# A change to a kernel

A Trainium2 kernel in raw Bass. Each change is traced through the code before it is run; then its result is given, and at the end why.

## The inputs

From the reference program:

~~~python
kernel_name = 'mk_seq_preln_d1_jaxref_r8_c0f7f3'
~~~

The reference program's inputs, by name, type and shape:

~~~text
L0_attn_x: float32 [4, 512, 128]
L0_attn_W_rvk: float32 [384, 128]
L0_attn_W_out: float32 [128, 128]
L0_attn_time_decay: float32 [128]
L0_attn_time_first: float32 [128]
L0_ffn_Wqkv: float32 [6, 128, 3072]
L0_ffn_q_scale: float32 [6, 64]
L0_ffn_k_scale: float32 [6, 64]
L0_ffn_Wo: float32 [6, 1024, 128]
L0_ffn_ln_g: float32 [6, 128]
L0_ffn_ln_b: float32 [6, 128]
L0_ffn_W1: float32 [6, 128, 682]
L0_ffn_b1: float32 [6, 682]
L0_ffn_W2: float32 [6, 341, 128]
L0_ffn_b2: float32 [6, 128]
~~~

## The kernel

This version passes the check below. Parts that the changes do not touch are left out, as marked.

~~~python
from contextlib import ExitStack
import numpy as np
import concourse.bass as bass
from concourse import mybir
F32 = mybir.dt.float32
F32R = mybir.dt.float32r
BF16 = mybir.dt.bfloat16
I32 = mybir.dt.int32
ALU = mybir.AluOpType
ACT = mybir.ActivationFunctionType
AX = mybir.AxisListType
P = 128
BATCH, SEQ = 4, 512
DEPTH, HEADS, DH, WINDOW = 6, 16, 64, 32
INNER = HEADS * DH
NBLK = SEQ // P
NWIN = P // WINDOW
ITEMS = DEPTH * BATCH
BLOCKS = ITEMS * NBLK
CHUNK = 512
# ... lines 21 to 26 left out
HID = [P, P, DIM_INNER - 2 * P]
NHID = len(HID)
# ... lines 29 to 32 left out
def shape_constants():
    ident = np.eye(P, dtype=np.float32)
# ... lines 35 to 58 left out
    return {"ident": ident, "center": center, "rot": rot,
            "mask": np.ascontiguousarray(mask.astype(np.float32))}
def need(eng, sem, value, most=None):
    value = value if most is None else min(value, most)
    if value > 0:
        eng.wait_ge(sem, value)
# ... lines 65 to 72 left out
class SplitWeights:
# ... lines 74 to 86 left out
    def split(self, pool, layer, c):
        n = self.slot(layer, c)
        pool.wait_ge(self.raw_loaded[c % 2], 16 * (W_CHUNKS // 2) * layer + 16 * (c // 2 + 1))
        pool.tensor_scalar(self.hi[:, n, :], self.raw[:, c % 2, :], 1.0, 0.0, ALU.mult, ALU.add).then_inc(self.hi_ready, 1)
# ... lines 91 to 115 left out
def build(nc, x, w_rvk, w_out, time_decay, time_first, w_qkv, q_scale, k_scale, w_o, ln_g, ln_b,
          w_1, b_1, w_2, b_2, ident_in, center_in, rot_in, mask_in, out):
    x_res_dram = nc.dram_tensor("x_res_scratch", (P, BATCH, SEQ), F32, kind="Internal").ap()
    with ExitStack() as whole:
# ... lines 120 to 123 left out
        bank = [whole.enter_context(nc.psum_tensor(f"bank{i}", [P, 512], F32)) for i in range(6)]
        wide = whole.enter_context(nc.psum_tensor("wide", [P, 2, 512], F32))
        bank += [wide[:, 0, :], wide[:, 1, :]]
        ident = sb("ident", [P, P])
# ... lines 128 to 130 left out
        vecs = sb("vecs", [P, 2 * NHID + 3, DEPTH])
        B1_UP, B1_GATE, B2, LN_G, LN_B = 0, NHID, 2 * NHID, 2 * NHID + 1, 2 * NHID + 2
# ... lines 133 to 138 left out
        time_mixing(nc, weights, w_qkv, bank, x, w_rvk, w_out, time_decay, time_first, q_scale, k_scale,
                    ln_g, ln_b, b_1, b_2, ident_in, center_in, rot_in, mask_in, ident, center,
                    mean_col, x_state, vecs, qk_rows, rot, mask_bf, ident_bf, x_res_dram, late)
        transformer(nc, bank, wide, weights, w_qkv, q_scale, k_scale, w_o, w_1, w_2, ident, center, mean_col, x_state, vecs,
                    qk_rows, rot, mask_bf, ident_bf, (B1_UP, B1_GATE, B2, LN_G, LN_B), x_res_dram, out, late)
def time_mixing(nc, weights, w_qkv, bank, x, w_rvk, w_out, time_decay, time_first, q_scale, k_scale,
                ln_g, ln_b, b_1, b_2, ident_in, center_in, rot_in, mask_in, ident, center,
                mean_col, x_state, vecs, qk_rows, rot, mask_bf, ident_bf, x_res_dram, late):
    N_TABLE_LOADS = 2 + 2 * 3
    N_VEC = DEPTH * (2 * NHID + 3)
    with ExitStack() as ctx:
# ... lines 150 to 176 left out
        xn_ready, xt_ready, xt_evac, k_ready, v_ready, r_ready, k_evac, v_evac, er_ready = (
            sem(s) for s in ("xn_ready", "xt_ready", "xt_evac", "k_ready", "v_ready", "r_ready", "k_evac", "v_evac", "er_ready"))
# ... lines 179 to 197 left out
        def _(sp):
# ... lines 199 to 202 left out
            sp.dma_start(ident[:], ident_in).then_inc(loaded_w, 16)
# ... lines 204 to 216 left out
            for c, src in ((2 * NHID, b_2), (2 * NHID + 1, ln_g), (2 * NHID + 2, ln_b)):
                sp.dma_start(vec_rows[DEPTH * c:DEPTH * (c + 1), :], src).then_inc(loaded_v, 16)
            for part in range(2):
                for j in range(NHID):
                    lo, c = part * DIM_INNER + j * P, part * NHID + j
# ... lines 222 to 233 left out
        def _(pool):
            seq = Chain(pool, pool_seq)
            def newton(b):
# ... lines 237 to 240 left out
                for n in range(3):
                    seq(pool.tensor_tensor(s, v_, y, ALU.mult))
                    seq(pool.tensor_tensor(s, s, y, ALU.mult))
                    seq(pool.tensor_scalar(s, s, -0.5, 1.5, ALU.mult, ALU.add))
# ... lines 245 to 247 left out
            def numerator(b):
# ... lines 249 to 258 left out
                pool.tensor_tensor(num[:], f1a[:], f2v[:], ALU.add).then_inc(num_ready, 1)
# ... lines 260 to 268 left out
        def _(dve):
            seq = Chain(dve, dve_seq)
            def root(v_, y, s, w, signal=None):
                seq(dve.tensor_scalar(y.bitcast(I32), v_.bitcast(I32), -0.5, float(0x5F3759DF), ALU.mult, ALU.add))
                seq(dve.tensor_tensor(s, v_, y, ALU.mult))
                seq(dve.tensor_tensor(w, s, y, ALU.mult))
                seq(dve.scalar_tensor_tensor(s, w, -10.0 / 3.0, w, ALU.add, ALU.mult))
                seq(dve.scalar_tensor_tensor(y, s, 5.0, y, ALU.add, ALU.mult))
                seq(dve.tensor_tensor(s, v_, y, ALU.mult))
                seq(dve.scalar_tensor_tensor(w, s, -27.0 / 1024.0, y, ALU.mult, ALU.mult))
                last = dve.scalar_tensor_tensor(y, w, 9.0 / 16.0, y, ALU.add, ALU.mult)
# ... lines 280 to 292 left out
            def spread(lo, hi):
                seq(dve.tensor_scalar(var[:, lo:hi], mv[:, lo:hi, 1], EPS, None, ALU.add))
                root(var[:, lo:hi], rstd[:, lo:hi], root_s[:, lo:hi], root_w[:, lo:hi])
            def layer_norm(b):
                if not real(b):
                    return
                for j in range(b * NBLK, (b + 1) * NBLK):
                    dve.tensor_scalar(xn[:, j, :], x_nat[:, j, :], mv[:, j, 0:1],
                                      rstd[:, j:j + 1], ALU.subtract, ALU.mult).then_inc(xn_ready, 1)
            def scan_maximum(b):
# ... lines 303 to 306 left out
                dve.tensor_tensor_scan(pp[:, p, 1:], w_neg[:].to_broadcast([P, SEQ]), k_s[:, p],
                                       NEG_BIG, ALU.add, ALU.max).then_inc(pp_ready, 1)
                dve.wait_ge(pp_ready, b + 1)
                need(dve, e1_ready, b - 1)
                dve.scalar_tensor_tensor(xd[:, p], pp[:, p, 0:SEQ], w_neg[:], k_s[:, p], ALU.add,
                                         ALU.subtract).then_inc(xd_ready, 1)
                need(dve, f1_ready, b - 1)
                dve.scalar_tensor_tensor(yd[:, p], k_s[:, p], first[:], pp[:, p, 0:SEQ], ALU.add,
                                         ALU.subtract).then_inc(yd_ready, 1)
            def scan_state(b):
# ... lines 317 to 322 left out
                dve.tensor_tensor_scan(bb[:, p, 1:], e1[:, p], e2[:, p], 0.0, ALU.mult, ALU.add).then_inc(bb_ready, 1)
                dve.wait_ge(e2v_ready, b + 1)
                dve.tensor_tensor_scan(aa[:, p, 1:], e1[:, p], e2v[:], 0.0, ALU.mult, ALU.add).then_inc(aa_ready, 1)
            def weigh_output(b):
# ... lines 327 to 332 left out
                dve.tensor_tensor(den[:], f1b[:], f2[:, p], ALU.add).then_inc(den_ready, 1)
                dve.wait_ge(er_ready, b + 1)
                dve.wait_ge(den_ready, b + 1)
                dve.scalar_tensor_tensor(den[:], er[:, p], 1.0, den[:], ALU.add, ALU.mult).then_inc(den2_ready, 1)
# ... lines 337 to 343 left out
            def residual(b):
# ... lines 345 to 351 left out
                dve.tensor_tensor(x_res[:, p], bank[5][:], x_t[:, b], ALU.add).then_inc(res_ready, 1)
            def seed(b):
# ... lines 354 to 358 left out
                seq(dve.tensor_scalar(var2[:, p], bank[7][:, 0:NBLK], EPS, None, ALU.add))
                dve.tensor_scalar(rstd2[:, p].bitcast(I32), var2[:, p].bitcast(I32), -0.5, float(0x5F3759DF),
                                  ALU.mult, ALU.add).then_inc(seeded, 1)
# ... lines 362 to 397 left out
        def _(act):
            def take_x(b):
# ... lines 400 to 403 left out
                act.copy(xn_t[:, b % 2], bank[0][:]).then_inc(xt_evac, 1)
                act.wait_ge(xt_ready, 2 * b + 2)
                act.copy(x_turned(b), bank[1][:]).then_inc(xt_evac, 1)
            def take_k(b):
# ... lines 408 to 411 left out
                act.copy(k_s[:, b % 2], bank[2][:]).then_inc(k_evac, 1)
            def take_vr(b):
# ... lines 414 to 418 left out
                act.copy(v_s[:, b % 2], bank[3][:]).then_inc(v_evac, 1)
# ... lines 420 to 444 left out
            def take_centred(b):
# ... lines 446 to 451 left out
                act.copy(xc[:, p], bank[6][:]).then_inc(cen_evac, 1)
# ... lines 453 to 455 left out
            act.copy(w_rvk_t[:].rearrange("p j c -> p (j c)"), bank[7][:, 0:3 * P]).then_inc(w_t_evac, 1)
# ... lines 457 to 464 left out
            act.copy(w_out_t, bank[7][:, 3 * P:4 * P]).then_inc(w_t_evac, 1)
            act.copy(ident_bf[:], ident[:]).then_inc(bf_ready, 1)
            act.wait_ge(loaded_t, 16 * N_TABLE_LOADS)
            act.copy(mask_bf[:].rearrange("p a c -> p (a c)"), mask_f[:].rearrange("p a c -> p (a c)")).then_inc(bf_ready, 1)
# ... lines 469 to 475 left out
            act.copy(vecs[:].rearrange("p c l -> p (c l)"), bank[1][:, 0:N_VEC]).then_inc(v_copied, 1)
# ... lines 477 to 479 left out
        def _(pe):
            def turn_x(b):
                if not real(b):
                    return
                pe.wait_ge(xn_ready, 4 * b + 4)
                need(pe, xt_evac, 2 * b - 1)
                for j in range(NBLK):
                    mm = pe.transpose(bank[0][:, j * P:(j + 1) * P], xn[:, b * NBLK + j, :], ident[:])
                mm.then_inc(xt_ready, 1)
                pe.wait_ge(loaded_x[b], 16)
                need(pe, xt_evac, 2 * b)
                for j in range(NBLK):
                    mm = pe.transpose(bank[1][:, j * P:(j + 1) * P], x_nat[:, b * NBLK + j, :], ident[:])
                mm.then_inc(xt_ready, 1)
# ... lines 494 to 503 left out
            def centre(b):
# ... lines 505 to 512 left out
                for j in range(NBLK):
                    mm = pe.matmul(bank[7][:, j:j + 1], xsq[:, p, j * P:(j + 1) * P], mean_col[:], start=True, stop=True)
                mm.then_inc(st_ready, 1)
# ... lines 516 to 521 left out
            def widen(b):
# ... lines 523 to 525 left out
                for j in range(NBLK):
                    mm = pe.transpose(bank[7][:, j * P:(j + 1) * P],
                                      rstd2[:, b % 2, j:j + 1].to_broadcast([P, P]), ident[:])
                mm.then_inc(bc_ready, 1)
            pe.wait_ge(loaded_w, 32)
            for j in range(3):
                mm = pe.transpose(bank[7][:, j * P:(j + 1) * P], w_rvk_nat[:, j, :], ident[:])
            mm.then_inc(w_t_ready, 1)
# ... lines 534 to 539 left out
            pe.transpose(bank[7][:, 3 * P:4 * P], w_out_nat[:], ident[:]).then_inc(w_t_ready, 1)
# ... lines 541 to 548 left out
            pe.wait_ge(loaded_v, 16 * (3 + 2 * NHID))
            pe.transpose(bank[1][:, 0:N_VEC], vec_rows[:], ident[0:N_VEC, 0:N_VEC]).then_inc(v_turned, 1)
def transformer(nc, bank, wide, weights, w_qkv, q_scale, k_scale, w_o, w_1, w_2, ident, center, mean_col, x_state, vecs, qk_rows,
                rot, mask_bf, ident_bf, vec_at, x_res_dram, out, late):
    B1_UP, B1_GATE, B2, LN_G, LN_B = vec_at
    V0, Q0, Q1, K0, K1, V1 = range(6)
    QK_OF = {Q0: 0, Q1: 1, K0: 2, K1: 3}
    TAIL_STEPS = 10
    STEPS = BLOCKS + TAIL_STEPS
# ... lines 558 to 563 stand in the diff
        def sb(name, shape, dt=F32):
            return ctx.enter_context(nc.sbuf_tensor(name, shape, dt))
        def sem(name):
            return ctx.enter_context(nc.semaphore(name))
        def sems(name, n):
            return [sem(f"{name}{i}") for i in range(n)]
        xs = sb("xs", [P, SEQ])
        xs_hi, xs_lo = sb("xs_hi", [P, SEQ], F32R), sb("xs_lo", [P, SEQ], F32R)
        w_hi, w_lo, tables = weights.hi, weights.lo, weights.tables
        qk = sb("qk", [P, 2, QK_CHUNKS, CHUNK])
        qk_sin = sb("qk_sin", [P, SINES, CHUNK])
        squares = sb("squares", [P, 2, CHUNK])
# ... lines 576 to 580 left out
        probs = sb("probs", [P, 2, 2, 512])
# ... lines 582 to 587 left out
        w_2_s = sb("w_2_s", [P, NHID, P])
        w_1_hi, w_1_lo = sb("w_1_hi", [P, 2 * NHID, P], F32R), sb("w_1_lo", [P, 2 * NHID, P], F32R)
        xn_hi, xn_lo = sb("xn_hi", [P, SEQ], F32R), sb("xn_lo", [P, SEQ], F32R)
        x1, xs2, hidden = sb("x1", [P, 2, SEQ]), sb("xs2", [P, SEQ]), sb("hidden", [P, NHID, SEQ])
        xc = xn = sb("xc_xn", [P, SEQ])
        xsq = gated = sb("xsq_gated", [P, SEQ])
        x_res, o_nat = weights.raw[:, 0, :], weights.raw[:, 1, :].rearrange("p (j c) -> p j c", c=P)
        x_res_loaded, x1_full, out_turned, out_taken = sem("x_res_loaded"), sem("x1_full"), sem("out_turned"), sem("out_taken")
        out_stored = sem("out_stored")
# ... lines 597 to 599 left out
        projected, qk_turned, scored, p_turned = sems("projected", 6), sems("qk_turned", 4), sem("scored"), sems("p_turned", 2)
        weighed, o_turned, wo_done = sems("weighed", 2), sems("o_turned", 2), sem("wo_done")
        centred, var_done, rstd_wide = sem("centred"), sem("var_done"), sem("rstd_wide")
        gate_ready, up_ready, y_ready = sem("gate_ready"), sem("up_ready"), sem("y_ready")
        rotated, summed, rooted = sems("rotated", 4), sems("summed", 4), sem("rooted")
        maxed, shifted, inverted, o_normed = sems("maxed", 2), sems("shifted", 2), sems("inverted", 2), sems("o_normed", 2)
        x1_done, var_taken, xn_scaled = sem("x1_done"), sem("var_taken"), sem("xn_scaled")
        hidden_ready, x2_done = sem("hidden_ready"), sem("x2_done")
        dve_seq, constants_ready = sem("dve_seq"), sem("constants_ready")
        v_taken, squared, qk_taken = sems("v_taken", 2), sems("squared", 4), sems("qk_taken", 4)
        exp_done, p_taken, o_taken = sems("exp_done", 2), sems("p_taken", 2), sems("o_taken", 2)
        xs_copied, xs2_ready, cen_taken = sem("xs_copied"), sem("xs2_ready"), sem("cen_taken")
        xn_ready, gelu_done = sem("xn_ready"), sem("gelu_done")
        added, normed, xs_ready = sems("added", 4), sems("normed", 4), sem("xs_ready")
        raw_used, tables_ready = weights.raw_used, weights.tables_ready
        def live(g):
            return 0 <= g < BLOCKS
        def real(item):
            return 0 <= item < ITEMS
        def layer_of(item):
            return item // BATCH
        def last(item):
            return ITEMS - BATCH <= item < ITEMS
# ... lines 623 to 633 stand in the diff
            return bank[c % 2]
        block = ctx.enter_context(nc.Block())
        @block.sync
        def _(sp):
            def move_v(g):
                if not live(g):
                    return
                item, t = divmod(g, NBLK)
                sp.wait_ge(v_taken[0], g + 1)
                sp.wait_ge(v_taken[1], g + 1)
# ... lines 644 to 658 left out
                    return
                b = m % BATCH
                need(sp, x1_full, b)
                sp.wait_ge(w_1_split, 4 * DEPTH)
                if b == BATCH - 1:
                    sp.wait_ge(late.stored[1], 32)
                sp.dma_start(x_res, x_res_dram[:, b, :]).then_inc(x_res_loaded, 16)
            def store(m):
                if not last(m):
# ... lines 668 to 674 stand in the diff
                need(sp, scored, 2 * (step - 1), 2 * BLOCKS)
            for step in range(STEPS):
                item, t = divmod(step, NBLK)
                layer = layer_of(item + 1)
                if step == 1:
                    sp.wait_ge(late.res_ready, BATCH)
                    sp.dma_start(x_res_dram[:, BATCH - 1, :], late.x_res).then_inc(late.stored[1], 16)
                if item % BATCH == 0 and item < ITEMS and t == 2:
# ... lines 683 to 710 left out
            sp.wait_ge(out_stored, 16 * BATCH)
        @block.gpsimd
        def _(pool):
# ... lines 714 to 720 left out
            def add(g, c):
                if not live(g):
                    return
                pool.wait_ge(rotated[c], g + 1)
                pool.tensor_tensor(qk[:, g % 2, c, :], qk[:, g % 2, c, :], qk_sin[:, (QK_CHUNKS * g + c) % SINES, :], ALU.add).then_inc(added[c], 1)
# ... lines 726 to 733 left out
            def split_xn(m):
# ... lines 735 to 737 left out
                pool.tensor_tensor(xn_lo[:], xn[:], xn_hi[:].bitcast(F32), ALU.subtract).then_inc(xn_ready, 1)
            def add_first_residual(m):
# ... lines 740 to 744 left out
                pool.tensor_tensor(x1[:, m % 2, :], x1[:, m % 2, :], x_res, ALU.add).then_inc(x1_full, 1)
            split_tokens(0, 0)
            split_tokens(0, 1)
            for step in range(STEPS):
# ... lines 749 to 753 left out
                def split_w_1(layer, part):
                    raw = weights.raw[:].rearrange("p a c -> p (a c)")[:, part * DIM_INNER:(part + 1) * DIM_INNER]
                    whole, j = (NHID - 1) * P, part * NHID
                    pieces = ((raw[:, 0:whole].rearrange("p (j c) -> p j c", c=P), slice(j, j + NHID - 1), slice(0, P)),
                              (raw[:, whole:].unsqueeze(1), slice(j + NHID - 1, j + NHID), slice(0, DIM_INNER - whole)))
                    pool.wait_ge(w_1_loaded, 16 * (layer + 1))
                    need(pool, up_ready, NHID * BATCH * layer)
                    for n, (src, tiles, cols) in enumerate(pieces):
                        count = 4 * layer + 2 * part + n + 1
                        pool.tensor_scalar(w_1_hi[:, tiles, cols], src, 1.0, 0.0, ALU.mult, ALU.add).then_inc(w_1_rounded, 1)
# ... lines 764 to 773 left out
                add(step - 1, 2)
                if opening:
                    split_weights(layer, K1)
                normalise(step - 1, 0)
                if item % BATCH == 1 and item < ITEMS and t >= 2:
                    split_w_1(layer, t - 2)
                if ending:
                    split_weights(layer + 1, Q1)
                add(step, 0)
# ... lines 783 to 791 stand in the diff
                    split_tokens(item + 1, 0)
                if t == 0 and item > 0:
                    split_tokens(item, 1)
                normalise(step - 1, 1)
                if t == 0:
                    add_first_residual(item - 2)
                add(step, 3)
                if middle and t == 0:
# ... lines 800 to 806 left out
        def _(dve):
# ... lines 808 to 810 left out
            for z in (w_1_hi, w_1_lo):
                for j in (NHID - 1, 2 * NHID - 1):
                    dve.tensor_scalar(z[:, j, HID[-1]:P], ident[:, HID[-1]:P], 0.0, 0.0, ALU.mult, ALU.add).then_inc(constants_ready, 1)
# ... lines 814 to 838 left out
            def sum_squares(g, c):
                if not live(g):
                    return
                dve.wait_ge(squared[c], g + 1)
                dve.tensor_reduce(norm2[:, c * HPC:(c + 1) * HPC],
                                  squares[:, c % 2, :].rearrange("p (h d) -> p h d", d=DH),
                                  AX.X, ALU.add).then_inc(summed[c], 1)
            def root(g):
# ... lines 847 to 853 left out
                if live(g):
                    for c in range(QK_CHUNKS):
                        dve.wait_ge(summed[c], g + 1)
# ... lines 857 to 862 left out
                seq(dve.tensor_scalar(y.bitcast(I32), x.bitcast(I32), -0.5, float(0x5F3759DF), ALU.mult, ALU.add))
                seq(dve.tensor_tensor(s, x, y, ALU.mult))
                seq(dve.tensor_tensor(w, s, y, ALU.mult))
                seq(dve.scalar_tensor_tensor(s, w, -10.0 / 3.0, w, ALU.add, ALU.mult))
                seq(dve.scalar_tensor_tensor(y, s, 5.0, y, ALU.add, ALU.mult))
                seq(dve.tensor_tensor(s, x, y, ALU.mult))
                seq(dve.scalar_tensor_tensor(w, s, -27.0 / 1024.0, y, ALU.mult, ALU.mult))
                dve.scalar_tensor_tensor(y, w, 9.0 / 16.0, y, ALU.add, ALU.mult).then_inc(rooted, 1)
# ... lines 871 to 876 left out
            def shift(g, r):
# ... lines 878 to 880 left out
                need(dve, p_turned[r], g - 1)
                dve.tensor_tensor(probs[:, g % 2, r, :].rearrange("p (s k) -> p s k", k=2 * WINDOW),
                                  bank[4 + r][:].rearrange("p (s k) -> p s k", k=2 * WINDOW),
                                  row_max[:, r, :].unsqueeze(2).to_broadcast([P, HPC, 2 * WINDOW]),
                                  ALU.subtract).then_inc(shifted[r], 1)
            def normalise(g, m):
# ... lines 887 to 893 left out
                dve.tensor_tensor(o[:, m, :, :, :], sums[:, :, :, 0:DH],
                                  row_sum[:, m, :, :].unsqueeze(3).to_broadcast([P, 2, 4, DH]),
                                  ALU.mult).then_inc(o_normed[m], 1)
            def residual(g):
# ... lines 898 to 902 left out
                dve.tensor_tensor(x1[:, item % 2, cols], bank[4][:, 0:P], batch_slot(item)[:, cols],
                                  ALU.add).then_inc(x1_done, 1)
            def late_residual():
                dve.wait_ge(late.o_ready, BATCH)
                dve.tensor_tensor(late.x_res, bank[5][:], late.x_t, ALU.add).then_inc(late.res_ready, 1)
            def late_var():
                dve.wait_ge(late.st_ready, BATCH)
                dve.tensor_scalar(norm2[:, NORMS:], bank[7][:, 0:NBLK], EPS, None, ALU.add).then_inc(late.seeded, 1)
# ... lines 911 to 914 left out
            def take_var(m):
# ... lines 916 to 918 left out
                dve.tensor_scalar(norm2[:, NORMS:], bank[4][:, 0:NBLK], EPS, None, ALU.add).then_inc(var_taken, 1)
            def scale_xn(m):
# ... lines 921 to 923 left out
                dve.wait_ge(cen_taken, 2 * (m + 1))
                need(dve, up_ready, NHID * m)
                dve.scalar_tensor_tensor(xn[:], xc[:], vecs[:, LN_G, layer_of(m):layer_of(m) + 1], bank[4][:],
                                         ALU.mult, ALU.mult).then_inc(xn_scaled, 1)
            def gate(m, j):
                if not real(m):
                    return
                n = HID[j]
                dve.wait_ge(gelu_done, NHID * m + j + 1)
                dve.wait_ge(up_ready, NHID * m + j + 1)
                need(dve, y_ready, m)
                dve.scalar_tensor_tensor(hidden[0:n, j, :], up_bank(m, j)[0:n, :],
                                         vecs[0:n, B1_UP + j, layer_of(m):layer_of(m) + 1],
                                         gated_of(m, j)[0:n, :], ALU.add, ALU.mult).then_inc(hidden_ready, 1)
            def finish_item(m):
                if not real(m):
                    return
                dve.wait_ge(y_ready, m + 1)
                dve.wait_ge(x1_done, NBLK * (m + 1))
                if last(m):
                    dve.wait_ge(x1_full, m % BATCH + 1)
                dve.scalar_tensor_tensor(batch_slot(m), bank[5][:], vecs[:, B2, layer_of(m):layer_of(m) + 1],
# ... lines 946 to 960 stand in the diff
                if step == 1:
                    late_state()
                maximum(step - 2, 0)
                maximum(step - 2, 1)
                shift(step - 2, 0)
                sum_squares(step, 0)
                shift(step - 2, 1)
                rotate(step, 2)
# ... lines 969 to 980 stand in the diff
                    late_var()
                normalise(step - 2, 0)
        @block.scalar
        def _(act):
            half = P // 2
            def shift_tokens(item, part):
                if not real(item):
                    return
                xb = batch_slot(item)
                lo, hi = part * SEQ // 2, (part + 1) * SEQ // 2
                before, lo1 = 3 * (2 * item + part), max(lo, 1)
                need(act, x2_done, item - BATCH + 1)
# ... lines 993 to 995 left out
                act.copy(xs[0:half, lo:hi], xb[0:half, lo:hi]).then_inc(xs_copied, 1)
                act.copy(xs[half:P, lo1:hi], xb[half:P, lo1 - 1:hi - 1]).then_inc(xs_copied, 1)
                act.wait_ge(xs_copied, before + 2)
                need(act, projected[V1], NBLK * (item - 1) + 2 * part + 2)
                act.copy(xs_hi[:, lo:hi], xs[:, lo:hi]).then_inc(xs_copied, 1)
            def take_v(g, n):
# ... lines 1002 to 1009 left out
                act.copy(v[:, t, 1, n * HPC:(n + 1) * HPC, 0:DH],
                         bank_of(c)[:].rearrange("p (h d) -> p h d", d=DH)).then_inc(v_taken[n], 1)
            def square(g, c):
# ... lines 1013 to 1015 left out
                need(act, summed[(c + 2) % 4], g + 1 if c >= 2 else g)
                act.activation(squares[:, c % 2, :], bank_of(Q0 + c)[:], ACT.Square).then_inc(squared[c], 1)
            def take_qk(g, c):
# ... lines 1019 to 1025 left out
                act.copy(dst, bank[2 + c % 2][:].rearrange("p (h d) -> p h d", d=P)).then_inc(qk_taken[c], 1)
            def exponentiate(g, r):
                if not live(g):
                    return
                act.wait_ge(shifted[r], g + 1)
                act.activation(probs[:, g % 2, r, :], probs[:, g % 2, r, :], ACT.Exp, scale=QK_SCALE).then_inc(exp_done[r], 1)
            def take_probs(g, r):
                if not live(g):
                    return
                act.wait_ge(p_turned[r], g + 1)
                need(act, weighed[1], 2 * g)
                act.copy(p_t[:, r, :, :], bank[2 + r][:].rearrange("p (s q) -> p s q", q=P)).then_inc(p_taken[r], 1)
            def take_o(g, m):
# ... lines 1039 to 1043 left out
                act.copy(dst[:, :, m, :, :],
                         bank[2 + m][:].rearrange("p (w a q) -> p w a q", w=2, q=WINDOW)).then_inc(o_taken[m], 1)
            def shift_tail(m):
                if not real(m):
                    return
                act.wait_ge(x1_done, NBLK * (m + 1))
                need(act, centred, m)
                act.copy(xs2[0:half, :], x1[0:half, m % 2, :]).then_inc(xs2_ready, 1)
                act.copy(xs2[half:P, 1:SEQ], x1[half:P, m % 2, 0:SEQ - 1]).then_inc(xs2_ready, 1)
            def take_centred(m):
# ... lines 1054 to 1061 stand in the diff
                act.wait_ge(late.cen_ready, BATCH)
                act.activation(late.xsq, bank[6][:], ACT.Square).then_inc(late.cen_evac, 1)
                act.copy(late.xc, bank[6][:]).then_inc(late.cen_evac, 1)
            def bias_xn(m):
                if not real(m):
                    return
                act.wait_ge(xn_scaled, m + 1)
                bias = vecs[:, LN_B, layer_of(m):layer_of(m) + 1]
                act.activation(xn_hi[:], xn[:], ACT.Identity, bias=bias).then_inc(xn_copied, 1)
                act.wait_ge(xn_copied, 2 * m + 1)
                act.activation(xn[:], xn[:], ACT.Identity, bias=bias).then_inc(xn_copied, 1)
            def gelu(m, j):
                if not real(m):
                    return
                n = HID[j]
                act.wait_ge(gate_ready, NHID * m + j + 1)
# ... lines 1078 to 1083 stand in the diff
                if not last(m):
# ... lines 1085 to 1112 stand in the diff
                if step == 0:
                    late_centred()
                take_o(step - 3, 1)
                exponentiate(step - 2, 0)
                take_qk(step - 1, 3)
                exponentiate(step - 2, 1)
                if t == 0 and item > 0:
                    shift_tokens(item, 1)
# ... lines 1121 to 1130 stand in the diff
        @block.tensor
        def _(pe):
            def lean(step, t):
                return 3 * NBLK <= step < BLOCKS and step % NBLK == t
            def project(g, c):
                if not live(g):
                    return
                item, t = divmod(g, NBLK)
                if t == 0:
# ... lines 1140 to 1144 left out
                if c == V0:
                    need(pe, squared[3], g)
                if c == Q0:
                    need(pe, v_taken[1], g)
                if c == Q1:
                    pe.wait_ge(v_taken[0], g + 1)
                if c >= K0:
                    pe.wait_ge(squared[c - 2 - Q0], g + 1)
# ... lines 1153 to 1162 left out
            def late_variance():
                pe.wait_ge(late.cen_evac, 2 * BATCH - 1)
                for j in range(NBLK):
                    mm = pe.matmul(bank[7][:, j:j + 1], late.xsq[:, j * P:(j + 1) * P], mean_col[:], start=True, stop=True)
                mm.then_inc(late.st_ready, 1)
            def late_widen():
                pe.wait_ge(late.seeded, BATCH)
                pe.wait_ge(rooted, 1)
                for j in range(NBLK):
                    mm = pe.transpose(bank[7][:, j * P:(j + 1) * P],
                                      rnorm[:, 0, NORMS + j:NORMS + j + 1].to_broadcast([P, P]), ident[:])
                mm.then_inc(late.bc_ready, 1)
            def turn_qk(g, c, before, value):
# ... lines 1176 to 1180 left out
                for j in range(4):
                    mm = pe.transpose(bank[2 + c % 2][:, j * P:(j + 1) * P],
                                      qk[:, g % 2, c, j * P:(j + 1) * P], ident[:])
                mm.then_inc(qk_turned[c], 1)
# ... lines 1185 to 1192 left out
            def score(g, step):
                if not live(g):
                    return
                item, t = divmod(step, NBLK)
                if not lean(step, 3):
                    for c in range(QK_CHUNKS):
                        pe.wait_ge(qk_taken[c], g + 1)
                    need(pe, x1_done, g - 1)
                    need(pe, shifted[0], g)
                    need(pe, shifted[1], g)
# ... lines 1203 to 1209 stand in the diff
                    need(pe, cen_taken, 2 * item, 2 * ITEMS)
                if t == 0:
                    need(pe, var_taken, item - 1, ITEMS)
                for h in range(4):
                    for r in range(2):
                        row = slice(DH * r, DH * (r + 1))
                        cuts = mask_cuts(step, 2 * h + r)
                        for part, cols in enumerate(map(slice, cuts, cuts[1:])):
# ... lines 1218 to 1221 left out
                for s in range(2):
                    for place in range(NWIN):
                        w = 2 * (place % 2) + place // 2
                        col = (NWIN * s + place) * 2 * WINDOW
                        for h in range(4):
                            pair = 4 * s + h
                            for r in range(2):
                                row = slice(DH * r, DH * (r + 1))
                                mm = pe.matmul(bank[4 + r][WINDOW * h:WINDOW * (h + 1), col:col + 2 * WINDOW],
# ... lines 1231 to 1233 left out
                                if s == 1 and place == NWIN - 1 and h == 3:
                                    mm.then_inc(scored, 1)
            def turn_probs(g, r):
# ... lines 1237 to 1242 left out
                else:
                    need(pe, qk_taken[3], g + 2, BLOCKS)
                    if g + 2 > BLOCKS:
                        need(pe, o_taken[1], g)
                for j in range(4):
                    mm = pe.transpose(bank[2 + r][:, j * P:(j + 1) * P], probs[:, g % 2, r, j * P:(j + 1) * P], ident[:])
                mm.then_inc(p_turned[r], 1)
            def weigh(g, m):
# ... lines 1251 to 1253 left out
                if m == 0:
                    pe.wait_ge(p_taken[1], g + 1)
                    pe.wait_ge(v_moved[t], (16 if t == 0 else 32) * (item + 1))
                    if not lean(g + 2, 2):
                        pe.wait_ge(p_taken[0], g + 1)
                        need(pe, o_normed[1], g)
                    if g == 0:
                        pe.wait_ge(late.xl_ready, BATCH)
                else:
                    pe.wait_ge(o_normed[0], g + 1)
                for s in range(2):
                    for r in range(2):
                        quad = 2 * s + r
                        for h in range(4):
                            for w in range(2):
                                row = slice(2 * WINDOW * w, 2 * WINDOW * (w + 1))
                                mm = pe.matmul(wide[WINDOW * h:WINDOW * (h + 1), w, quad * (DH + 1):(quad + 1) * (DH + 1)],
                                               p_t[row, r, 2 * s + m, WINDOW * h:WINDOW * (h + 1)],
                                               v[row, t, m, 8 * s + 2 * h + r, :], start=True, stop=True)
                                if quad == 3 and h == 3:
                                    mm.then_inc(weighed[m], 1)
            def turn_o(g, m):
                if not live(g):
                    return
                if m == 1 or not lean(g + 3, 3):
                    pe.wait_ge(o_normed[m], g + 1)
                if m == 0 or not lean(g + 3, 2):
                    need(pe, qk_taken[m], g + 2, BLOCKS)
                if g + 2 > BLOCKS:
                    pe.wait_ge(p_taken[m], g + 1)
                for w in range(2):
                    for s in range(2):
                        mm = pe.transpose(bank[2 + m][:, (2 * w + s) * P:(2 * w + s + 1) * P],
                                          o[:, m, w, 2 * s:2 * s + 2, :].rearrange("p r d -> p (r d)"), ident[:])
                mm.then_inc(o_turned[m], 1)
            def merge_heads(g):
# ... lines 1290 to 1292 left out
                if not lean(g + 3, 2):
# ... lines 1294 to 1296 left out
                    need(pe, x1_done, g)
                need(pe, shifted[0], g + 2, BLOCKS)
                for p in range(PAIRS):
                    mm = pe.matmul(bank[4][:, 0:P], w_o_s[:, layer % 2, p, :], o_t[:, g % 2, p, :],
                                   start=(p == 0), stop=(p == PAIRS - 1))
                mm.then_inc(wo_done, 1)
            def centre(m):
                if not real(m):
                    return
# ... lines 1306 to 1313 stand in the diff
                    return
                pe.wait_ge(cen_taken, 2 * (m + 1))
                need(pe, x1_done, NBLK * (m + 1) + 1, BLOCKS)
                for j in range(NBLK):
                    mm = pe.matmul(bank[4][:, j:j + 1], xsq[:, j * P:(j + 1) * P], mean_col[:], start=True, stop=True)
                mm.then_inc(var_done, 1)
            def widen_rstd(m):
                if not real(m):
                    return
                g = NBLK * (m + 1) + NBLK - 1
                pe.wait_ge(rooted, root_count(g))
                for j in range(NBLK):
                    mm = pe.transpose(bank[4][:, j * P:(j + 1) * P],
                                      rnorm[:, g % 2, NORMS + j:NORMS + j + 1].to_broadcast([P, P]), ident[:])
                mm.then_inc(rstd_wide, 1)
            def expand(m, j):
                if not real(m):
                    return
# ... lines 1332 to 1344 stand in the diff
                sides = ((gate_bank(m, j), NHID + j, gate_ready), (up_bank(m, j), j, up_ready))
                def from_hi(dst, tile):
                    pe.matmul(dst[:], w_1_hi[:, tile, :], xn_hi[:], start=True, stop=False)
                    pe.matmul(dst[:], w_1_lo[:, tile, :], xn_hi[:], start=False, stop=False)
                def from_lo(dst, tile, signal):
                    pe.matmul(dst[:], w_1_hi[:, tile, :], xn_lo[:], start=False, stop=True).then_inc(signal, 1)
                if j == 0:
                    for dst, tile, signal in sides:
                        from_hi(dst, tile)
                    pe.wait_ge(xn_ready, m + 1)
                    for dst, tile, signal in sides:
                        from_lo(dst, tile, signal)
                else:
                    for dst, tile, signal in sides:
                        from_hi(dst, tile)
                        from_lo(dst, tile, signal)
            def contract(m):
                if not real(m):
                    return
# ... lines 1364 to 1369 stand in the diff
                    if m == ITEMS - 1:
                        pe.wait_ge(hidden_ready, NHID * m + j + 1)
                    mm = pe.matmul(bank[5][:], w_2_s[0:n, j, :], hidden[0:n, j, :], start=(j == 0), stop=(j == NHID - 1))
                mm.then_inc(y_ready, 1)
            def keep_busy(n):
                for _ in range(n):
                    pe.matmul(wide[:, 1, :], ident_bf[:], mask_bf[:, 1, :], start=True, stop=True)
            def turn_out(m):
                if not last(m):
                    return
# ... lines 1380 to 1405 stand in the diff
                turn_o(step - 3, 1)
                project(step, K0)
                if step == 0:
                    late_centre()
                project(step, K1)
                if step == 0:
                    late_variance()
                if step == 1:
# ... lines 1414 to 1428 stand in the diff
                if t == 3:
                    variance(item - 1)
                project(step, V1)
# ... lines 1432 to 1438 stand in the diff
        "L0_ffn_W1", "L0_ffn_b1", "L0_ffn_W2", "L0_ffn_b2"]
def kernel(**inputs):
    import numpy as _np
    import concourse.bacc as _bacc
    from concourse import mybir as _mybir
    from concourse.bass_utils import run_bass_kernel_spmd as _run
    nc = _bacc.Bacc("TRN2", target_bir_lowering=False, num_devices=1)
    arrays, args = {}, []
# ... lines 1447 to 1456 left out
~~~

## The check

Each version is built for the chip and then run in the instruction-level simulator with its race detector on. The run must end, and the outputs must be finite and agree with the reference within bounds. A version can fail by a data race, a semaphore race, a deadlock, NaN or inf, wrong values, a read of memory that it has not written, or a refusal by the build. The simulator fills memory that was never written with NaN and refuses most reads of bytes that still belong to an earlier tile.

## Change 1, to the kernel above

~~~diff
--- before.py
+++ after.py
@@ -558,6 +558,7 @@
     PAD = WINDOW
     NORMS = QK_CHUNKS * HPC
     N_CONST = 9
+    HELD = ITEMS - 2
     SINES = 3
     FIRST_SPLIT = 3 * NBLK
     with ExitStack() as ctx:
@@ -623,11 +624,21 @@
         def batch_slot(item):
             return x_state[:, item % BATCH, :]
         def gate_bank(m, j):
-            return bank[(5, 1, 3)[j]] if m == ITEMS - 1 else bank[5]
+            if m == HELD:
+                return bank[1]
+            return bank[(6, 1, 3)[j]] if m == ITEMS - 1 else bank[5]
         def up_bank(m, j):
+            if m == HELD:
+                return bank[0]
             return bank[(4, 0, 2)[j]] if m == ITEMS - 1 else bank[4]
         def gated_of(m, j):
+            if m == HELD and j > 0:
+                return probs[:, 0, j - 1, :]
             return xs2 if m == ITEMS - 1 and j == 1 else gated
+        def out_bank(m):
+            return bank[7] if m == HELD else bank[5]
+        def o_nat_of(b):
+            return squares[:, 0, :].rearrange("p (j c) -> p j c", c=P) if b == BATCH - 1 else o_nat
         def root_count(g):
             return g + 1 if live(g) else BLOCKS + 1
         def bank_of(c):
@@ -668,7 +679,7 @@
                     return
                 b = m % BATCH
                 sp.wait_ge(out_taken, b + 1)
-                sp.dma_start(out[b].rearrange("(j p) c -> p j c", p=P), o_nat).then_inc(out_stored, 16)
+                sp.dma_start(out[b].rearrange("(j p) c -> p j c", p=P), o_nat_of(b)).then_inc(out_stored, 16)
             load_w_o(0)
             load_w_2(0)
             def behind_scores(step):
@@ -783,9 +794,9 @@
                 if opening:
                     split_weights(layer, V1)
                 normalise(step - 1, 2)
-                add(step, 1)
                 if t == 0:
                     split_xn(item - 2)
+                add(step, 1)
                 if ending:
                     split_weights(layer + 1, K0)
                 if t == NBLK - 1:
@@ -946,15 +957,22 @@
                                          x1[:, m % 2, :], ALU.add, ALU.add).then_inc(x2_done, 1)
             for step in range(STEPS):
                 item, t = divmod(step, NBLK)
-                if t == 1:
+                held = item - 2 == HELD
+                if t == 1 and not held:
                     gate(item - 2, 1)
                 root(step - 1)
                 rotate(step, 0)
+                if step == BLOCKS + 4:
+                    gate(HELD, 2)
                 if t == 0:
                     scale_xn(item - 2)
-                if t == 1:
+                if step == BLOCKS + 4:
+                    finish_item(HELD)
+                if t == 1 and not held:
                     gate(item - 2, 2)
                 normalise(step - 3, 1)
+                if step == BLOCKS + 2:
+                    gate(HELD, 0)
                 rotate(step, 1)
                 if step == 0:
                     late_residual()
@@ -969,12 +987,14 @@
                 residual(step - 3)
                 sum_squares(step, 1)
                 rotate(step, 3)
-                if t == 0:
+                if t == 0 and not held:
                     gate(item - 2, 0)
+                if step == BLOCKS + 3:
+                    gate(HELD, 1)
                 if t == 3:
                     take_var(item - 1)
                 sum_squares(step, 2)
-                if t == 1:
+                if t == 1 and not held:
                     finish_item(item - 2)
                 sum_squares(step, 3)
                 if step == 0:
@@ -1054,8 +1074,11 @@
                 if not real(m):
                     return
                 act.wait_ge(centred, m + 1)
-                need(act, hidden_ready, NHID * m)
-                need(act, up_ready, NHID * m)
+                need(act, hidden_ready, NHID * m if m < ITEMS - 1 else NHID * HELD + 1)
+                if m < ITEMS - 1:
+                    need(act, up_ready, NHID * m)
+                else:
+                    act.wait_ge(xn_ready, m)
                 act.activation(xsq[:], bank[5][:], ACT.Square).then_inc(cen_taken, 1)
                 act.copy(xc[:], bank[5][:]).then_inc(cen_taken, 1)
             def late_centred():
@@ -1078,6 +1101,8 @@
                 if j == 0:
                     act.wait_ge(var_done, m + 1)
                 need(act, hidden_ready, NHID * m + j - (m == ITEMS - 1 and j > 0))
+                if m == HELD and j > 0:
+                    act.wait_ge(p_turned[j - 1], BLOCKS)
                 act.activation(gated_of(m, j)[0:n, :], gate_bank(m, j)[0:n, :], ACT.Gelu,
                                bias=vecs[0:n, B1_GATE + j, layer_of(m):layer_of(m) + 1]).then_inc(gelu_done, 1)
             def take_out(m):
@@ -1085,28 +1110,38 @@
                     return
                 b = m % BATCH
                 act.wait_ge(out_turned, b + 1)
-                need(act, out_stored, 16 * b)
-                act.copy(o_nat.rearrange("p j c -> p (j c)"), bank[5][:]).then_inc(out_taken, 1)
+                if b < BATCH - 1:
+                    need(act, out_stored, 16 * b)
+                else:
+                    act.wait_ge(summed[2], BLOCKS)
+                act.copy(o_nat_of(b).rearrange("p j c -> p (j c)"), out_bank(m)[:]).then_inc(out_taken, 1)
             act.wait_ge(constants_ready, N_CONST)
             shift_tokens(0, 0)
             shift_tokens(0, 1)
             for step in range(STEPS):
                 item, t = divmod(step, NBLK)
-                if t == 1:
+                held = item - 2 == HELD
+                if t == 1 and not held:
                     gelu(item - 2, 1)
                 if t == 2:
                     shift_tokens(item + 1, 0)
                 if t == 3:
                     shift_tail(item - 1)
+                if step == BLOCKS + 3:
+                    gelu(HELD, 1)
                 take_v(step, 0)
                 take_qk(step - 2, 0)
-                if t == 1:
+                if t == 1 and not held:
                     gelu(item - 2, 2)
+                if step == BLOCKS + 5:
+                    take_out(HELD)
                 take_qk(step - 2, 1)
                 if t == 0:
                     bias_xn(item - 2)
                 if t == 3:
                     take_centred(item - 1)
+                if step == BLOCKS + 3:
+                    gelu(HELD, 2)
                 square(step, 0)
                 take_o(step - 3, 0)
                 square(step, 1)
@@ -1121,10 +1156,12 @@
                 square(step, 2)
                 take_probs(step - 2, 0)
                 take_probs(step - 2, 1)
-                if t == 2:
+                if t == 2 and not held:
                     take_out(item - 2)
-                if t == 0:
+                if t == 0 and not held:
                     gelu(item - 2, 0)
+                if step == BLOCKS + 1:
+                    gelu(HELD, 0)
                 square(step, 3)
                 take_qk(step - 1, 2)
                 take_v(step, 1)
@@ -1203,7 +1240,7 @@
                 if t == 0:
                     need(pe, xn_scaled, item - 1, ITEMS)
                 if t == 1:
-                    need(pe, hidden_ready, NHID * (item - 1), NHID * ITEMS)
+                    need(pe, hidden_ready, NHID * (item - 1), NHID * HELD)
                 if t == 2:
                     need(pe, x2_done, item - 1, ITEMS)
                 if t == 3:
@@ -1306,8 +1343,8 @@
                 pe.wait_ge(xs2_ready, 2 * (m + 1))
                 if not lean(NBLK * (m + 1) + 3, 3):
                     need(pe, shifted[1], NBLK * (m + 1) + 1, BLOCKS)
-                    need(pe, x2_done, m, ITEMS)
-                need(pe, out_taken, m - (ITEMS - BATCH), BATCH)
+                    need(pe, x2_done, m, HELD)
+                need(pe, out_taken, m - (ITEMS - BATCH), BATCH - 2)
                 pe.matmul(bank[5][:], center[:], xs2[:], start=True, stop=True).then_inc(centred, 1)
             def variance(m):
                 if not real(m):
@@ -1332,13 +1369,19 @@
                 if j == 0:
                     pe.wait_ge(w_1_split, 4 * (layer_of(m) + 1))
                     pe.wait_ge(xn_copied, 2 * m + 1)
-                    need(pe, shifted[1], NBLK * (m + 2) - 1, BLOCKS)
-                    need(pe, x1_done, NBLK * (m + 2) - 2, BLOCKS)
+                    if m == HELD:
+                        pe.wait_ge(v_taken[1], BLOCKS)
+                        pe.wait_ge(squared[3], BLOCKS)
+                    elif m == ITEMS - 1:
+                        pe.wait_ge(o_normed[1], BLOCKS)
+                        pe.wait_ge(x1_done, BLOCKS)
+                    else:
+                        need(pe, shifted[1], NBLK * (m + 2) - 1, BLOCKS)
+                        need(pe, x1_done, NBLK * (m + 2) - 2, BLOCKS)
                 elif m < ITEMS - 1:
                     pe.wait_ge(hidden_ready, NHID * m + j)
                 elif j == 1:
-                    pe.wait_ge(v_taken[1], BLOCKS)
-                    pe.wait_ge(squared[3], BLOCKS)
+                    pe.wait_ge(hidden_ready, NHID * m)
                 else:
                     pe.wait_ge(o_taken[0], BLOCKS)
                     pe.wait_ge(o_taken[1], BLOCKS)
@@ -1364,6 +1407,9 @@
                 pe.wait_ge(w_2_loaded, 32 * (layer_of(m) + 1))
                 if m < ITEMS - 1:
                     pe.wait_ge(hidden_ready, NHID * (m + 1))
+                if m >= HELD:
+                    pe.wait_ge(cen_taken, 2 * ITEMS)
+                    need(pe, x2_done, m, HELD + 1)
                 need(pe, shifted[1], NBLK * (m + 2), BLOCKS)
                 for j in range(NHID):
                     n = HID[j]
@@ -1380,26 +1426,27 @@
                 pe.wait_ge(x2_done, m + 1)
                 need(pe, shifted[1], NBLK * (m + 2) + 1, BLOCKS)
                 for j in range(NBLK):
-                    mm = pe.transpose(bank[5][:, j * P:(j + 1) * P], batch_slot(m)[:, j * P:(j + 1) * P], ident[:])
+                    mm = pe.transpose(out_bank(m)[:, j * P:(j + 1) * P], batch_slot(m)[:, j * P:(j + 1) * P], ident[:])
                 mm.then_inc(out_turned, 1)
             for step in range(STEPS):
                 item, t = divmod(step, NBLK)
+                held = item - 2 == HELD
                 turn_qk(step - 2, 0, qk_taken[2], step - 1)
                 project(step, V0)
                 project(step, Q0)
-                if t == 1:
+                if t == 1 and not held:
                     expand(item - 2, 2)
-                if step == BLOCKS + 3:
-                    keep_busy(5)
                 if t == 3:
                     centre(item - 1)
                 if step == 0:
                     late_output()
                 weigh(step - 3, 1)
                 if step == BLOCKS + 4:
-                    keep_busy(8)
+                    expand(HELD, 2)
                 if t == 0:
                     widen_rstd(item - 2)
+                if step == BLOCKS + 4:
+                    contract(HELD)
                 project(step, Q1)
                 turn_o(step - 3, 0)
                 score(step - 2, step)
@@ -1414,15 +1461,17 @@
                     late_widen()
                 turn_qk(step - 1, 3, o_taken[1], step - 2)
                 merge_heads(step - 3)
-                if t == 1:
+                if step == BLOCKS + 2:
+                    expand(HELD, 1)
+                if step == BLOCKS + 5:
+                    turn_out(HELD)
+                if t == 1 and not held:
                     contract(item - 2)
                 turn_probs(step - 2, 0)
                 turn_probs(step - 2, 1)
-                if step == BLOCKS + 4:
-                    keep_busy(13)
-                if t == 0:
+                if t == 0 and not held:
                     expand(item - 2, 0)
-                if t == 2:
+                if t == 2 and not held:
                     turn_out(item - 2)
                 if step == BLOCKS + 3:
                     keep_busy(4)
@@ -1432,7 +1481,9 @@
                 turn_qk(step - 1, 2, p_taken[0], step - 1)
                 weigh(step - 2, 0)
                 turn_qk(step - 1, 1, p_taken[1], step - 1)
-                if t == 0:
+                if step == BLOCKS + 1:
+                    expand(HELD, 0)
+                if t == 0 and not held:
                     expand(item - 2, 1)
 _INS = ["L0_attn_x", "L0_attn_W_rvk", "L0_attn_W_out", "L0_attn_time_decay", "L0_attn_time_first",
         "L0_ffn_Wqkv", "L0_ffn_q_scale", "L0_ffn_k_scale", "L0_ffn_Wo", "L0_ffn_ln_g", "L0_ffn_ln_b",
~~~

### Trace

1. The diff in order (ITEMS 24, BLOCKS 96, HELD 22, NHID 3, STEPS 106; `held` covers steps 96 to 99).
- Selectors: item 22 uses gate bank 1, up bank 0, `gated` then `probs[:, 0, 0]` and `probs[:, 0, 1]`, output bank 7. Item 23's j=0 gate moves from bank 5 to bank 6. Its output is staged in `squares[:, 0]`.
- `store`: source becomes `o_nat_of(b)`.
- Pool: `split_xn` goes ahead of `add(step, 1)`.
- DVE: item 22's gates move to steps 98, 99, 100 and its finish to 100.
- ACT: `take_centred(23)` waits change; item 22's gelus go to 97, 99, 99 and its `take_out` to 101; `take_out(23)` waits on `summed[2]`.
- PE: waits change in `score`, `centre`, `expand`, `contract`; item 22's expands go to 97, 98, 100, contract to 100, turn_out to 101; three `keep_busy` calls go.

2. Are banks 0 and 1 free for `expand(HELD, 0)` at the end of step 97? It waits for `v_taken[1]` 96 (bank 1, V1 of block 95) and `squared[3]` 96 (bank 0, K1). A rotate could still read bank 0 on DVE. However, `score(95)` earlier in PE step 97 is not lean (`step < BLOCKS` is false) and waits `qk_taken[c]` 96 for every c, and a taken chunk is downstream of `rotated`. Both banks are free.

3. Do ACT and PE block each other at step 97? ACT sits in `gelu(22, 0)` until `gate_ready` 67, which comes from the end of PE step 97. Before that PE needs `p_taken` 96 and `o_taken[1]` 95. On ACT, `take_o(94, 1)` and both `take_probs(95, ...)` stand ahead of the gelu. `weigh(95, 0)` needs `o_normed[1]` 95, from DVE's `normalise(94, 1)` in step 97. There is no cycle.

4. Step 98. PE `turn_o(95, 1)` waits `o_normed[1]` 96; DVE issues `normalise(95, 1)` before `gate(HELD, 0)`. That gate needs gelu 67 and up 67, both from step 97. `merge_heads(95)` then lets `residual(95)` run, and `expand(22, 1)` waits `hidden_ready` 66+1 = 67. Since the gate follows its gelu, 67 also covers both readers of banks 0 and 1.

5. Step 99. ACT runs `shift_tail(23)` (x1_done 96), `gelu(22, 1)` (gate 68, hidden 67), `take_centred(23)`, then `gelu(22, 2)`, which waits for `gate_ready` 69 from PE step 100. Is anything PE needs first queued behind that gelu? PE needs `cen_taken` 48 for `variance(23)`, posted ahead of it, and `hidden_ready` 68 from DVE `gate(22, 1)`. `take_var(23)` follows that gate, and `root(99)` opens DVE step 100. So `expand(22, 2)` is reached and ACT is released.

6. Does `take_centred(23)` clobber live data? It writes `xsq`, which is `gated`, and `xc`, which is `xn`. Item 22 reads `gated` only for j=0, and the wait is `NHID * HELD + 1` = 67, exactly that gate. The Pool reader of `xn` is `split_xn(22)`; `act.wait_ge(xn_ready, m)` asks 23, its increment. PE reads only `xn_hi` and `xn_lo`; those are rewritten after `scale_xn(23)`, which still needs `up_ready` 69.

7. The `probs` reuse: slot 0 last held block 94, slot 1 block 95. `act.wait_ge(p_turned[j - 1], BLOCKS)` puts the gelu after the transposes of both, and no later exponentiate exists. The two slices are F32 [P, 512], legal SBUF inputs beside one PSUM input.

8. Bank 5. `centre(23)` now asks x2_done 22 and out_taken 2: items 20 and 21 are the last contracted and turned out in bank 5 before it. `score(95)` also wrote that bank, and `shifted[1]` 96 covers its reader. `contract(22)` waits `cen_taken` 48, so both ACT reads of the centred values are over. `contract(23)` waits x2_done 23, covering `finish_item(22)`. `turn_out(23)` waits x2_done 24.
`score` at step 97 asks only hidden 66. Item 22 no longer uses banks 4 and 5, so that is enough.

9. Step 100. PE: `expand(22, 2)` (hidden 68), `widen_rstd(23)` (rooted 97), `contract(22)` (hidden 69), `expand(23, 0)`, `expand(23, 1)`. DVE: root, `gate(22, 2)`, `scale_xn(23)`, `finish_item(22)`, `gate(23, 0)`. DVE's waits on PE are each fed by an earlier PE item: up 69, rstd_wide, y_ready 23, then up 70. `gate(23, 0)` overwrites `hidden` after y_ready 23. No circular wait appears.

10. Banks for item 23. Bank 4: `xn_copied` 47 follows `scale_xn(23)`, its reader. Bank 6: `o_normed[1]` 96 covers the last normalise. Banks 1 and 0 at j=1: `hidden_ready` 69 covers item 22's gelu and gate. Banks 3 and 2 keep the `o_taken` waits.

11. Bank 7. `keep_busy(4)` at step 99 follows `turn_o(95, 1)`, which saw `o_normed[1]` 96. `turn_out(22)` at 101 comes later on PE, and the Trainium skill's TensorE page says matmuls start and complete in program order. ACT waits `out_turned` 3. No other engine touches bank 7 then.

12. Output staging. `take_out(22)` waits out_stored 32 before reusing `o_nat`. `take_out(23)` writes `squares[:, 0]`; `summed[2]` 96 covers its last reader, and chunk 0's read was ordered by `square(95, 2)`'s need on `summed[0]`. Stores 22 and 23 may be in flight together on `out_stored`. Can partial increments meet a wait? Nobody waits for 48; only the final 64 is asked, and that needs everything.

13. SP order of `store(22)` against the residual load for item 23 is left out. Suppose the store comes first: it needs `take_out(22)` at ACT step 101, behind `gelu(23, 2)`. That needs `expand(23, 2)` and `gate(23, 0)`, neither of which needs `x1_full` 4. Only `finish_item(23)` does, last in DVE's work. Either order ends.

14. Pool's move: `split_xn(item-2)` now blocks `add(step, 1)`. Its input comes from `bias_xn`, fed by `scale_xn` and `widen_rstd`. DVE issues `scale_xn` before `rotate(step, 1)`, PE issues the widen before `project(step, Q1)`, and ACT issues `bias_xn` before `square(step, 0)`. None waits on `added[1]` of that step. At steps 8 and 92 the order is the same.

15. Weighing. Items 22 and 23 share layer 5, so no weight is replaced during the delay, and x1 slots 0 and 1 have no later item. The riskiest new access is `take_centred(23)` overwriting `xsq_gated` and `xc_xn` while item 22 is half done; hidden 67 with `act.wait_ge(xn_ready, m)` closes it. No printed line leaves a fault, so the forecast is a pass, with residual doubt over the unseen SP lines.

Verdict before the run: it passes the check (chance of passing: 85 in 100).

### Result

The version passed the check. It also gave the right result on a Trainium2 chip.

## Why change 1 passed

A near version deadlocked:

~~~text
DeadlockException: Deadlock detected!
simulate(): machine quiescent with 45 timeline(s) still parked — deadlock:
  core 0 I-11162: parked on SemWait { wait: SyncWait { sync_type: semaphore, id: 188, ant_name: Some("scored"), wait_mode: sem_ge_imm, wait_value: Some(192), wait_reg: None }, receive_overhead_ns: 7 }
  core 0 I-1328: parked on SemWait { wait: SyncWait { sync_type: semaphore, id: 165, ant_name: Some("out_taken"), wait_mode: sem_ge_imm, wait_value: Some(3), wait_reg: None }, receive_overhead_ns: 0 }
[cut]
~~~

From that version to this one:

~~~diff
--- before.py
+++ after.py
@@ -1241,5 +1241,5 @@
                     need(pe, xn_scaled, item - 1, ITEMS)
                 if t == 1:
-                    need(pe, hidden_ready, NHID * (item - 1), NHID * ITEMS)
+                    need(pe, hidden_ready, NHID * (item - 1), NHID * HELD)
                 if t == 2:
                     need(pe, x2_done, item - 1, ITEMS)
@@ -1344,5 +1344,5 @@
                 if not lean(NBLK * (m + 1) + 3, 3):
                     need(pe, shifted[1], NBLK * (m + 1) + 1, BLOCKS)
-                    need(pe, x2_done, m, ITEMS)
+                    need(pe, x2_done, m, HELD)
                 need(pe, out_taken, m - (ITEMS - BATCH), BATCH - 2)
                 pe.matmul(bank[5][:], center[:], xs2[:], start=True, stop=True).then_inc(centred, 1)
~~~

The tail was easiest to break at two PE waits that still counted item 22's old schedule. `score(95)` runs at step 97, with item 24 and t = 1. The near version's wait, `need(pe, hidden_ready, NHID * (item - 1), NHID * ITEMS)`, asks 69. Counts 67 to 69 come from item 22's gates, at DVE steps 98 to 100. The first needs `expand(HELD, 0)`, which stands later in PE's own step 97, so PE waits on work queued behind it. The message fits: `scored` rises by two per block, and 192 needs block 95. The parked `out_taken` 3 is likely `store(22)`, a consequence.

The cap `NHID * HELD` asks 66, items 0 to 21. That suffices because item 22's gate and up tiles sit in banks 1 and 0, while `score` writes banks 4 and 5.

The cap in `centre(23)` avoids a second cycle of this kind: 23 would need `finish_item(22)`, whose `contract(22)` comes at step 100, after `centre(23)` at step 99. That cap alone was not run. Bank 5 stays ordered by x2_done 22 there and by `cen_taken` 48 in `contract(22)`.

The deciding rule comes from the code and the message: a wait must not need an increment produced behind it on its own queue.

The trace in hindsight. Step 8 reached both deciding values, hidden 66 and x2_done 22, but weighed them only for bank reuse. It did not see that 69 or 23 would make PE wait on its own later work. Steps 3, 5 and 9 traced the remaining order without a cycle.

Step 8 is false in "Item 22 no longer uses banks 4 and 5": only its gate and up tiles moved, to banks 1 and 0, and its output tile, to bank 7. `variance(22)` and `widen_rstd(22)` write bank 4, and `centre(22)` and `contract(22)` write bank 5. `contract(22)` follows `score(95)` on PE, and the readers of the other three are covered by the waits of the scores at steps 95 and 96 (`cen_taken` 46, `xn_scaled` 23, `var_taken` 23), so the conclusion stands.

Step 13 rested on left-out SP lines. The simulator pass settles that doubt for the simulator, and the reported chip run gave the right result.

To carry over. When one item's stages are moved later in a hand-ordered queue, recompute every counting wait that used the old order, and check that no wait on that queue needs an increment whose source now comes after it.
